# A change to a kernel

A Trainium2 kernel in raw Bass. Each change is traced through the code before it is run; then its result is given, and at the end why.

## The inputs

The reference program's inputs, by name, type and shape:

~~~text
x: float32 [2, 2048, 512]
cond_1024: float32 [2, 512]
L0_cond_Wm: float32 [512, 3072]
L0_cond_bm: float32 [3072]
L0_cond_Lam_re: float32 [128]
L0_cond_Lam_im: float32 [128]
L0_cond_B_re: float32 [128, 512]
L0_cond_B_im: float32 [128, 512]
L0_cond_C_re: float32 [512, 128]
L0_cond_C_im: float32 [512, 128]
L0_cond_D_diag: float32 [512]
L0_cond_log_step: float32 [128]
L0_cond_Wc: float32 [512, 1024]
L0_cond_bc: float32 [1024]
L0_cond_W1: float32 [512, 2048]
L0_cond_b1: float32 [2048]
L0_cond_W2: float32 [2048, 512]
L0_cond_b2: float32 [512]
L1_cond_ln_g: float32 [512]
L1_cond_ln_b: float32 [512]
L1_cond_Wg: float32 [512, 512]
L1_cond_bg: float32 [512]
L1_cond_Wb: float32 [512, 512]
L1_cond_bb: float32 [512]
L1_cond_Wqkv: float32 [1536, 512]
L1_cond_bqkv: float32 [1536]
L1_cond_Wp: float32 [512, 512]
L1_cond_bp: float32 [512]
L1_cond_W1: float32 [2048, 512]
L1_cond_b1: float32 [2048]
L1_cond_W2: float32 [512, 2048]
L1_cond_b2: float32 [512]
~~~

## The kernel

This version passes the check below. Parts that the changes do not touch are left out, as marked.

~~~python
import concourse.bass as bass
from concourse import mybir
from contextlib import ExitStack
B, L, D = 2, 2048, 512
OPERAND_STEP = 128
P = 128
KT = D // P
FF = 2048
FT = FF // P
HEADS, HD = 16, 32
HG = P // HD
NG = HEADS // HG
CH = 512
NCH = L // CH
TT = CH // P
# ... lines 16 to 22 left out
V_GAIN_A, V_SHIFT_A, V_GAIN_F, V_SHIFT_F, V_GAIN_1, V_SHIFT_1, V_GATE_A, V_GATE_F = range(8)
NV, NVC = 8, 7
# ... lines 25 to 46 left out
def ln_inverse(dve, root, mean2, var, inv, off, chain, at):
# ... lines 48 to 50 left out
    dve.wait_ge(chain, at + 2)
    dve.tensor_tensor(off[:, :], off[:, :], var[:, :], ALU.mult).then_inc(chain, 1)
    dve.wait_ge(chain, at + 3)
    dve.tensor_scalar(off[:, :], off[:, :], -0.5, 1.5, ALU.mult, ALU.add).then_inc(chain, 1)
    dve.wait_ge(chain, at + 4)
    dve.tensor_tensor(inv[:, :], inv[:, :], off[:, :], ALU.mult).then_inc(chain, 1)
    dve.wait_ge(chain, at + 5)
    dve.scalar_tensor_tensor(out=off[:, :], in0=mean2[:, :], scalar=-0.5, in1=inv[:, :], op0=ALU.mult, op1=ALU.mult).then_inc(chain, 1)
def wqkv_rows(a):
    return a["L1_cond_Wqkv"].rearrange("(m p j) k -> j p m k", p=P, j=3)
def prep_stage(nc, sb, sem, psum, a, ident, columns, s5, x, wgb, lent, vec_dram):
    wm = lent[:5] + [s5["y_first"]]
# ... lines 63 to 71 stand in the diff
    b_bar = sb("b_bar", [P, 2, D])
    tmp = sb("prep_tmp", [P, D])
    scr = sb("prep_scr", [P, 64])
    pow2 = sb("prep_pow2", [P, 1], I32)
    u, u_hi, u_lo, norm, prod, gate = (s5[n] for n in ("u", "u_hi0", "u_lo0", "norm", "prod", "gate"))
    c_in = [u[n][:, :].rearrange("d (k q) -> d k q", q=P) for n in range(2)]
    stats, moment = s5["stats"], s5["moment"]
    var, root, rough, square, inv, off = (s5[n] for n in ("var", "root", "rough", "square", "inv", "off"))
    ld_lam, ld_b, ld_cd, ld_cond, ld_row, ld_wc, ld_wgb = (sem(f"prep_ld_{n}") for n in ("lam", "b", "cd", "cond", "row", "wc", "wgb"))
    ld_wm = [sem(f"prep_ld_wm{n}") for n in range(2)]
    ident_ready = sem("ident_ready")
    cond_tp, cond_ready = sem("cond_tp"), sem("cond_ready")
    sec_ready, rows_copied = sem("sec_ready"), sem("rows_copied")
    gb_tp, gb_ready = sem("gb_tp"), sem("gb_ready")
# ... lines 86 to 100 stand in the diff
    def rows(v, n):
        return v.rearrange("(o n d) -> o n d", o=1, n=n)
    with nc.Block() as block:
        @block.sync
        def _(sp):
            def load_wm(n):
                sp.dma_start(wm[n][:, :, :], a["L0_cond_Wm"].rearrange("(k p) n -> p k n", p=P)[:, :, n * D:(n + 1) * D]).then_inc(ld_wm[n // 4], 16)
            sp.dma_start(cond[:, :], a["cond_1024"]).then_inc(ld_cond, 16)
            for n, name in enumerate(("Lam_re", "Lam_im", "log_step")):
# ... lines 110 to 112 left out
            for n, name in enumerate(("B_re", "B_im")):
                sp.dma_start(b_in[:, n, :], a["L0_cond_" + name]).then_inc(ld_b, 16)
            for n in range(2, 4):
                load_wm(n)
# ... lines 117 to 124 stand in the diff
            sp.dma_start(d_rows[:, :], a["L0_cond_D_diag"].rearrange("(k p) -> k p", p=P)).then_inc(ld_cd, 16)
            sp.dma_start(x[1][:, :, :], a["x"][1, 0:CH].rearrange("(t p) d -> p t d", p=P)).then_inc(ld_x[1], 16)
            for n, name in enumerate(("Wg", "Wb")):
                sp.dma_start(wgb[n][:, :, :], a["L1_cond_" + name].rearrange("(m p) k -> p m k", p=P)).then_inc(ld_wgb, 16)
            for n in range(4, 6):
# ... lines 130 to 153 stand in the diff
        @block.tensor
        def _(pe):
            def project(group):
                for k in range(KT):
# ... lines 158 to 173 stand in the diff
                mm = pe.transpose(psum[:, SMALL, k * B:(k + 1) * B], cond[:, k * P:(k + 1) * P], ident[0:B, 0:B])
            mm.then_inc(cond_tp, 1)
            pe.wait_ge(cond_ready, 1)
# ... lines 177 to 179 left out
            for part in range(2):
                for k in range(KT):
                    mm = pe.transpose(psum[:, BOTH + part, k * P:(k + 1) * P], b_bar[:, part, k * P:(k + 1) * P], ident[:, :])
                mm.then_inc(b_tp, 1)
            pe.wait_ge(ld_cd, 48)
            pe.transpose(psum[:, SECOND, 0:KT], d_rows[:, :], ident[0:KT, 0:KT]).then_inc(d_tp, 1)
            for n in range(2):
                for k in range(KT):
# ... lines 188 to 222 stand in the diff
                act.wait_ge(sec_ready, group + 1)
                act.activation(out, projection(group, n), ACT.Identity, bias=plus).then_inc(rows_copied, 1)
# ... lines 225 to 276 stand in the diff
            def link(instruction):
                done[0] += 1
                instruction.then_inc(chain, 1)
                dve.wait_ge(chain, done[0])
            used = [0]
            def col():
                used[0] += 1
                return scr[:, used[0] - 1:used[0]]
# ... lines 285 to 300 left out
            def sine_cosine(sine, cosine, x):
# ... lines 302 to 312 left out
                link(dve.tensor_scalar(j, j, MAGIC, None, ALU.subtract))
# ... lines 314 to 321 left out
                link(dve.scalar_tensor_tensor(out=sine, in0=s, scalar=q, in1=sine, op0=ALU.mult, op1=ALU.add))
                link(dve.tensor_tensor(cosine, s, t, ALU.mult))
                link(dve.scalar_tensor_tensor(out=cosine, in0=c, scalar=q, in1=cosine, op0=ALU.mult, op1=ALU.subtract))
# ... lines 325 to 337 stand in the diff
            link(dve.tensor_tensor(mag, lr, lr, ALU.mult))
            link(dve.scalar_tensor_tensor(out=mag, in0=li, scalar=li, in1=mag, op0=ALU.mult, op1=ALU.add))
            link(dve.reciprocal(mag, mag))
            link(dve.tensor_tensor(u, l_im, li, ALU.mult))
            link(dve.scalar_tensor_tensor(out=u, in0=l_re, scalar=lr, in1=u, op0=ALU.mult, op1=ALU.add))
            link(dve.tensor_tensor(c_re, u, mag, ALU.mult))
            link(dve.tensor_tensor(w, l_re, li, ALU.mult))
            link(dve.scalar_tensor_tensor(out=w, in0=l_im, scalar=lr, in1=w, op0=ALU.mult, op1=ALU.subtract))
            link(dve.tensor_tensor(c_im, w, mag, ALU.mult))
            dve.wait_ge(ld_b, 32)
            link(dve.tensor_scalar(tmp[:, :], b_in[:, 1, :], c_im, None, ALU.mult))
            link(dve.scalar_tensor_tensor(out=b_bar[:, 0, :], in0=b_in[:, 0, :], scalar=c_re, in1=tmp[:, :], op0=ALU.mult, op1=ALU.subtract))
# ... lines 350 to 360 left out
            def invert(c):
# ... lines 362 to 364 left out
                dve.scalar_tensor_tensor(out=square[:, :], in0=rough[:, :], scalar=-0.5, in1=rough[:, :], op0=ALU.mult, op1=ALU.mult).then_inc(inverse, 1)
                dve.wait_ge(inverse, INVERSE * c + 2)
                dve.tensor_tensor(square[:, :], square[:, :], var[:, :], ALU.mult).then_inc(inverse, 1)
                dve.wait_ge(inverse, INVERSE * c + 3)
                wait_count(dve, norm_ready, TT * c)
                dve.scalar_tensor_tensor(out=inv[:, :], in0=square[:, :], scalar=1.5, in1=rough[:, :], op0=ALU.add, op1=ALU.mult).then_inc(inverse, 1)
                dve.wait_ge(inverse, INVERSE * c + 4)
                dve.scalar_tensor_tensor(out=off[:, :], in0=moment[:, :, 0], scalar=-1.0, in1=inv[:, :], op0=ALU.mult, op1=ALU.mult).then_inc(inverse, 1)
            moments(0)
            invert(0)
            for n in range(2):
# ... lines 376 to 411 stand in the diff
    y, norm = ahead["y"], ahead["norm"]
    gate, turned = ahead["gate"], ahead["aux"]
    c_hi, c_lo = ([sb(f"s5_c_{part}{b}", [P, 2, D], F32R) for b in range(B)] for part in ("hi", "lo"))
    d_hi, d_lo = ([sb(f"s5_d_{part}{b}", [P, KT, P], F32R) for b in range(B)] for part in ("hi", "lo"))
    d_gated, stats, moment = s5["d_gated"], s5["stats"], s5["moment"]
    var, root, rough, square, inv, off = (s5[n] for n in ("var", "root", "rough", "square", "inv", "off"))
    u, prod = s5["u"], s5["prod"]
    u_hi, u_lo = ([s5[f"u_{part}0"], sb(f"u_{part}1", [P, KT, CH], F32R), ahead[f"u_{part}"]] for part in ("hi", "lo"))
    state = [sb(f"state{b}", [P, 2, CH]) for b in range(B)]
    s_hi, s_lo = ([sb(f"s_{part}{b}", [P, 2, CH], F32R) for b in range(B)] for part in ("hi", "lo"))
    x_ld, (y_ld, y_st) = s5["x_ld"], ([sem(f"s5_{n}{b}") for b in range(B)] for n in ("y_ld", "y_st"))
    whi_ready, wlo_dve, small_ld, w_ld = (ahead[n] for n in ("whi_ready", "wlo_dve", "small_ld", "w_ld"))
    w1_ld, y_first_ld, start = sem("s5_w1_ld"), sem("s5_y_first_ld"), sem("s5_start")
    chi_ready, clo_ready, dg_ready, dhi_ready, dlo_ready = (sem(f"s5_{n}") for n in ("chi", "clo", "dg", "dhi", "dlo"))
    stat, aggregated, var_ready, root_ready, inverse = (s5[n] for n in ("stat", "aggregated", "var_ready", "root_ready", "inverse"))
    norm_ready, tr_ready, u_ready, ulo_ready, cg_ready = (s5[n] for n in ("norm_ready", "tr_ready", "u_ready", "ulo_ready", "cg_ready"))
# ... lines 428 to 433 stand in the diff
        return x[c % B] if c < STEPS else y_first
    def rows(dram, c):
        at = c % B * L + c // B * CH
        return dram.rearrange("b l d -> (b l) d")[at:at + CH].rearrange("(t p) d -> p t d", p=P)
    def sync(sp):
        def load_x(c):
            sp.wait_ge(norm_ready, TT * (c - 1))
            sp.dma_start(x[c % B][:, :, :], rows(a["x"], c)).then_inc(x_ld[c % B], 16)
# ... lines 442 to 450 left out
        for piece, tile in enumerate(w1_stage[:2]):
            sp.dma_start(tile[:, :, :], a["L0_cond_W1"].rearrange("(k p) f -> p k f", p=P)[:, :, piece * D:(piece + 1) * D]).then_inc(w1_ld, 16)
        for c in range(STEPS):
# ... lines 454 to 457 left out
            if c == B + 1:
                sp.dma_start(y_first[:, :, :], rows(y_dram, 0)).then_inc(y_first_ld, 16)
            if c == STEPS - 1:
                sp.wait_ge(wlo_dve, 1)
# ... lines 462 to 467 stand in the diff
            pe.wait_ge(norm_ready, TT * (c + 1))
# ... lines 469 to 477 stand in the diff
            for k in range(KT):
                pe.wait_ge(ulo_ready, KT * c + k + 1)
                for n in range(2):
                    mm = split_matmuls(nc, psum[:, BU + 2 * (c % B) + n, :], s5["b_hi"][:, k, n * P:(n + 1) * P],
                                       s5["b_lo"][:, k, n * P:(n + 1) * P], u_hi[c % NU][:, k, :], u_lo[c % NU][:, k, :], k == 0, k == KT - 1)
            mm.then_inc(bu_ready, 1)
        def project_out(c, ts):
            b = c % B
            for t in ts:
# ... lines 487 to 497 left out
                for k in range(KT):
                    mm = split_matmuls(nc, out[:, k * P:(k + 1) * P], u_hi[c % NU][:, k, tok], u_lo[c % NU][:, k, tok],
                                       d_hi[b][:, k, :], d_lo[b][:, k, :], False, k == KT - 1)
# ... lines 501 to 506 stand in the diff
            turn(c + 1, (2, 3))
            if c > 0:
                project_out(c - 1, range(1, TT))
        project_out(STEPS - 1, range(TT))
    def scalar(act):
        def take_root(c):
            act.wait_ge(var_ready, c + 1)
            act.activation(root[:, :], var[:, :], ACT.Sqrt).then_inc(root_ready, 1)
        def normalise(c):
            act.wait_ge(inverse, INVERSE * (c + 1))
# ... lines 517 to 520 left out
        def modulate(c):
            gain, shift = (columns[:, v, :, c % B] for v in ((V_GAIN_A, V_SHIFT_A) if c < STEPS else (V_GAIN_F, V_SHIFT_F)))
# ... lines 523 to 530 left out
        def split_state(c):
            for n in range(2):
# ... lines 533 to 535 left out
                act.activation(s_hi[c % B][:, n, :], state[c % B][:, n, :], ACT.Copy).then_inc(shi_ready, 1)
        for b in range(B):
            for n in range(2):
                act.wait_ge(cg_ready, 2 * b + n + 1)
                act.activation(c_hi[b][:, n, :], prod[:, 2 * b + n, :], ACT.Copy).then_inc(chi_ready, 1)
        normalise(1)
# ... lines 542 to 548 stand in the diff
            if c == STEPS - 2:
                act.wait_ge(norm_ready, TT * STEPS)
                act.wait_ge(w1_ld, 32)
                act.activation(ahead["w1_hi"][:, :, :], w1_stage[0][:, :, :], ACT.Copy).then_inc(whi_ready, 1)
    def vector(dve):
# ... lines 554 to 568 left out
        def invert(c):
# ... lines 570 to 573 left out
            dve.wait_ge(inverse, INVERSE * c + 2)
            dve.tensor_tensor(square[:, :], square[:, :], var[:, :], ALU.mult).then_inc(inverse, 1)
            dve.wait_ge(inverse, INVERSE * c + 3)
            if c > 0:
                dve.wait_ge(norm_ready, TT * c)
            dve.scalar_tensor_tensor(out=inv[:, :], in0=square[:, :], scalar=1.5, in1=rough[:, :], op0=ALU.add, op1=ALU.mult).then_inc(inverse, 1)
            dve.wait_ge(inverse, INVERSE * c + 4)
            dve.scalar_tensor_tensor(out=off[:, :], in0=moment[:, :, 0], scalar=-1.0, in1=inv[:, :], op0=ALU.mult, op1=ALU.mult).then_inc(inverse, 1)
        def add_rows(c, t):
            b = c % B
            if t == 0:
# ... lines 585 to 590 stand in the diff
            dve.wait_ge(dg_ready, B)
            for b in range(B):
                for k in range(KT):
                    dve.tensor_scalar(d_hi[b][:, k, :], ident[:, :], d_gated[:, b, k:k + 1], None, ALU.mult).then_inc(dhi_ready, 1)
            for b in range(B):
                for k in range(KT):
                    dve.wait_ge(dhi_ready, KT * b + k + 1)
                    dve.scalar_tensor_tensor(out=d_lo[b][:, k, :], in0=ident[:, :], scalar=d_gated[:, b, k:k + 1],
                                             in1=d_hi[b][:, k, :].bitcast(F32), op0=ALU.mult, op1=ALU.subtract).then_inc(dlo_ready, 1)
# ... lines 600 to 604 left out
        for c in range(STEPS):
# ... lines 606 to 616 left out
            for n, (v, table) in enumerate(((re, cos), (im, sin), (im, cos), (re, sin))):
                dve.tensor_tensor(prod[:, n, :], v, table[:, :], ALU.mult).then_inc(prod_ready, 1)
            dve.wait_ge(prod_ready, 4 * (c + 1))
            for n, out in enumerate((re, im)):
                dve.wait_ge(turned_ready, 2 * c + n + 1)
                dve.tensor_tensor_scan(out, decay[:, :], turned[:, n, :], state[b][:, n, CH - 1:CH], ALU.mult, ALU.add).then_inc(scan_ready, 1)
# ... lines 623 to 625 left out
            for n, (v, table) in enumerate(((re, cos), (im, sin), (im, cos), (re, sin))):
                dve.tensor_tensor(prod[:, n, :], v, table[:, :], ALU.mult).then_inc(back_ready, 1)
# ... lines 628 to 633 stand in the diff
        def turn(c):
            for n, op in enumerate((ALU.add, ALU.subtract)):
# ... lines 636 to 639 left out
        def turn_back(c):
            for n, op in enumerate((ALU.subtract, ALU.add)):
# ... lines 642 to 650 left out
        def split_state(c):
            for n in range(2):
                pool.wait_ge(shi_ready, 2 * c + n + 1)
                pool.tensor_tensor(s_lo[c % B][:, n, :], state[c % B][:, n, :], s_hi[c % B][:, n, :].bitcast(F32), ALU.subtract).then_inc(slo_ready, 1)
# ... lines 655 to 660 left out
    def finished(engine):
        engine.wait_ge(cy_ready, TT * STEPS)
# ... lines 663 to 668 stand in the diff
        engine.wait_ge(ulo_ready, KT * (STEPS + 1))
    return {"sync": sync, "tensor": tensor, "scalar": scalar, "vector": vector, "gpsimd": gpsimd,
            "finished": finished, "stored": stored, "first_input": first_input}
def ffn_stage(nc, sb, sem, psum, a, ident, columns, state_space, ahead, w1_middle, later, stage, y_first, vec_dram, y_dram, z_dram):
# ... lines 673 to 682 left out
    norm = ahead["norm"]
# ... lines 684 to 689 left out
    root, inv, off, mean2, var, diff = (sb(f"ffn_ln_{n}", [P, TT]) for n in ("root", "inv", "off", "mean2", "var", "diff"))
    u_hi, u_lo, b1_rows = ahead["u_hi"], ahead["u_lo"], ahead["b1_rows"]
# ... lines 692 to 698 left out
    gate_ld, b1_tp, consts = (sem(f"ffn_{n}") for n in ("gate_ld", "b1_tp", "consts"))
    whi_pool, wlo_pool = sem("ffn_whi_pool"), sem("ffn_wlo_pool")
    stat, root_ready, ln_chain, norm_ready = (sem(f"ffn_{n}") for n in ("stat", "root", "ln_chain", "norm"))
    tr_ready, uhi_ready, u_ready, ulo_ready = (sem(f"ffn_{n}") for n in ("tr", "uhi", "u", "ulo"))
# ... lines 703 to 705 left out
    ACC, H, TR = 0, 4, 6
# ... lines 707 to 726 left out
        tile, before = held(w, p)
# ... lines 728 to 849 left out
        def back(i, b, following, last=False):
# ... lines 851 to 864 left out
    def scalar(act):
# ... lines 866 to 880 left out
        def split(i, b):
            c = 2 * i + b
            for k in range(KT):
                act.wait_ge(tr_ready, KT * c + k + 1)
                act.wait_ge(ulo_ready, KT * c + k + 1)
                gain, shift = (V_GAIN_1, V_SHIFT_1) if isinstance(i, int) and i == NCH else (V_GAIN_F, V_SHIFT_F)
                act.activation(u[k % 2][:, :], psum[:, TR + k % 2, :], ACT.Identity, scale=columns[:, gain, k, b:b + 1],
                               bias=columns[:, shift, k, b:b + 1]).then_inc(u_ready, 1)
# ... lines 889 to 900 left out
        def back(i, b, nxt, last=False):
# ... lines 902 to 972 left out
        def back(i, b, nxt, last=False):
# ... lines 974 to 1062 left out
def load_max_rows(sp, queries, neg_rows, signal):
    row = queries[3 * HD:3 * HD + 1, :, :].bitcast(F32).rearrange("o h (t r i) -> o (h t) r i", r=4, i=32)
    for r in range(4):
        sp.dma_start(row[:, :, r, :], neg_rows[32 * r:32 * r + HG * TT, :].bitcast(F32)).then_inc(signal, 16)
def qkv_stage(nc, sb, sem, psum, a, ident, columns, feed, ahead, w1_middle, later, wq, rows_0, first, z_dram, sum_dram, q_dram, k_dram, v_dram):
# ... lines 1068 to 1078 left out
    norm = sb("qkv_norm", [P, TT, D])
    u_hi, u_lo = ([ahead[f"u_{n}"], sb(f"qkv_u_{n}1", [P, KT, CH], F32R)] for n in ("hi", "lo"))
    u = [sb(f"qkv_u{n}", [P, CH]) for n in range(2)]
    stats = sb("qkv_stats", [P, TT, 6])
    root, inv, off, mean2, var, diff = (sb(f"qkv_ln_{n}", [P, TT]) for n in ("root", "inv", "off", "mean2", "var", "diff"))
# ... lines 1084 to 1096 left out
    stat, root_ready, ln_chain, norm_ready = (sem(f"qkv_{n}") for n in ("stat", "root", "ln_chain", "norm"))
    tr_ready, uhi_ready, u_ready, ulo_ready = (sem(f"qkv_{n}") for n in ("tr", "uhi", "u", "ulo"))
    o_ready, ohi_ready, olo_ready = sem("qk_ready"), sem("qk_hi_ready"), sem("qk_lo_ready")
    v_ready, v_copied = sem("v_ready"), sem("v_copied")
    TR, QK, V = 0, 4, 2
# ... lines 1102 to 1221 left out
        def take_root(c):
            act.wait_ge(stat, MOMENT_STEPS * (c + 1))
            act.activation(root[:, :], var[:, :], ACT.Sqrt).then_inc(root_ready, 1)
# ... lines 1225 to 1336 left out
def attention_stage(nc, sb, sem, psum, a, ident, spare, wp, later, first, q_dram, k_dram, v_dram, att_dram):
    R = 3 * HD
# ... lines 1339 to 1342 left out
    NPROB, NPAIR, NQ = 6, 5, 3
# ... lines 1344 to 1363 left out
    rows = sb("att_rows", [HG * TT, P], F32R)
# ... lines 1365 to 1367 left out
    inv = sb("den_inverse", [P, CH // HD])
# ... lines 1369 to 1442 left out
        for row in range(3):
# ... lines 1444 to 1630 left out
    def vector(dve):
# ... lines 1632 to 1658 left out
        def gather(g):
            count = GROUPS[g][0] // PAIRS
            dve.wait_ge(sums_ready, g + 1)
            slot = ring_slot()
# ... lines 1663 to 1670 left out
        def split_weight(k):
            slot = ring_slot()
# ... lines 1673 to 1768 left out
def project_stage(nc, sb, sem, psum, a, attention, later, vec_dram, att_dram, sum_dram, out):
# ... lines 1770 to 1774 left out
    gain = [sb(f"gain{b}", [P, D]) for b in range(B)]
    shift = [sb(f"shift{b}", [P, D]) for b in range(B)]
# ... lines 1777 to 1785 left out
    rough, inv = ([sb(f"p_{n}{b}", [P, TT]) for b in range(B)] for n in ("rough", "inv"))
# ... lines 1787 to 1790 left out
    var_ready, root_ready, inverse = sem("p_var_ready"), sem("p_root_ready"), sem("p_inverse")
# ... lines 1792 to 1794 left out
    INVERSE = 4
# ... lines 1796 to 1812 left out
        for previous, at in zip([None] + order, order):
# ... lines 1814 to 1852 left out
    def scalar(act):
        def take_root(count):
            act.wait_ge(var_ready, count + 1)
            act.activation(root[:, :], var[:, :], ACT.Sqrt).then_inc(root_ready, 1)
# ... lines 1857 to 1860 left out
        def move(i, b, tiles=range(TT)):
# ... lines 1862 to 1886 left out
    def vector(dve):
# ... lines 1888 to 1893 left out
        def scale(i, b, t):
# ... lines 1895 to 1960 left out
        def finish(i, b, tiles=range(TT)):
# ... lines 1962 to 1973 left out
def cond_seq_kernel(nc, a, out):
    with ExitStack() as whole:
        used = []
        def sem(name):
            used.append(nc.alloc_semaphore(name))
            return used[-1]
        def scope(stack):
            def sb(name, shape, dtype=F32):
                return stack.enter_context(nc.sbuf_tensor(name, list(shape), dtype))
            return sb
        psum = whole.enter_context(nc.psum_tensor("psum", [P, 8, CH], F32))
        sb = scope(whole)
        ident = sb("ident", [P, P])
        columns = sb("columns", [P, NVC, KT, B])
# ... lines 1988 to 1990 left out
        vec_dram = scratch("vec_rows", [NV, B, D])
# ... lines 1992 to 2000 left out
        v_st = [nc.alloc_semaphore(f"v_st{n}") for n in range(2)]
# ... lines 2002 to 2008 left out
        with ExitStack() as block_0:
            first = {**first_tiles(scope(block_0)), "v_st": v_st}
        with ExitStack() as weights:
            keep = scope(weights)
            w1_stage = [raw_weight] + [keep(f"w1_stage{n}", [P, KT, D]) for n in (1, 2)]
# ... lines 2014 to 2020 left out
            lent = [tile[:, :, :] for tile in y + [ahead["norm"]] + lent]
            with ExitStack() as state_space:
                own = scope(state_space)
                s5 = {n: own(f"s5_{n}", [P, CH]) for n in ("cos", "sin", "decay")}
# ... lines 2025 to 2028 left out
                s5.update({n: own(f"ln_{n}", [P, TT]) for n in ("var", "root", "rough", "square", "inv", "off")})
                own("s5_pad", [P, OPERAND_STEP - 3 * HD])
                s5["u"] = [own(f"u{n}", [P, CH]) for n in range(2)]
                for part in ("hi", "lo"):
# ... lines 2033 to 2039 stand in the diff
                    prep_stage(nc, scope(stage), sem, psum, a, ident, columns, s5, x, w1_stage[1:], lent, vec_dram)
                ahead.update({n: sem(f"ahead_{n}") for n in ("whi_ready", "wlo_dve", "small_ld")})
                ahead["w_ld"] = [sem(f"ahead_w_ld{n}") for n in range(2)]
                with ExitStack() as stage:
                    one = s5_stage(nc, scope(stage), sem, psum, a, ident, columns, s5, x, ahead, w1_stage, y_first, vec_dram, y_dram)
            with ExitStack() as pieces:
# ... lines 2046 to 2048 left out
                with ExitStack() as stage:
                    two = ffn_stage(nc, scope(stage), sem, psum, a, ident, columns, one, ahead, w1_middle, later, w1_stage, y_first,
# ... lines 2051 to 2054 left out
            with nc.Block() as block:
                @block.sync
                def _(sp):
# ... lines 2058 to 2060 left out
                def _(pe):
# ... lines 2062 to 2064 left out
                def _(act):
# ... lines 2066 to 2068 left out
                def _(dve):
# ... lines 2070 to 2072 left out
                def _(pool):
# ... lines 2074 to 2087 left out
        with ExitStack() as stage:
            five = project_stage(nc, scope(stage), sem, psum, a, four, later, vec_dram, att_dram, sum_dram, out)
            with nc.Block() as block:
                @block.sync
                def _(sp):
# ... lines 2093 to 2095 left out
                def _(pe):
# ... lines 2097 to 2099 left out
                def _(act):
# ... lines 2101 to 2103 left out
                def _(dve):
# ... lines 2105 to 2107 left out
                def _(pool):
# ... lines 2109 to 2128 left out
~~~

## The check

Each version is built for the chip and then run in the instruction-level simulator with its race detector on. The run must end, and the outputs must be finite and agree with the reference within bounds. A version can fail by a data race, a semaphore race, a deadlock, NaN or inf, wrong values, a read of memory that it has not written, or a refusal by the build. The simulator fills memory that was never written with NaN and refuses most reads of bytes that still belong to an earlier tile.

## Change 1, to the kernel above

~~~diff
--- before.py
+++ after.py
@@ -63,9 +63,10 @@
     wc = [s5["raw_weight"], sb("wc", [P, KT, D])]
     cond = sb("cond", [B, D])
     cond_t = sb("cond_t", [P, KT, B])
-    ln_gb = sb("ln_gb", [B, 2, D])
     mod = sb("mod", [B, 10, D])
-    vec = sb("vec", [B, NV, D])
+    vec = sb("vec", [B, 3, D])
+    table = sb("prep_table", [P, 4, CH // 2])
+    late, radius = s5["late"], sb("radius", [P, 1])
     d_rows = sb("d_rows", [KT, P])
     lam = sb("lam", [P, 3])
     b_in = sb("b_in", [P, 2, D])
@@ -86,15 +87,16 @@
     d_tp, d_copied = sem("d_tp"), sem("d_copied")
     chain = sem("prep_chain")
     bbar_ready, c_tp, b_tp, c_copied, b_hi, b_lo = (sem(n) for n in ("bbar_ready", "c_tp", "b_tp", "c_copied", "prep_b_hi", "prep_b_lo"))
-    vec_ready, col_tp, col_ready = sem("vec_ready"), sem("col_tp"), sem("col_ready")
-    gate_stored, vec_stored, ld_x = sem("gate_stored"), sem("vec_stored"), [sem(f"prep_ld_x{b}") for b in range(B)]
-    gate_ld, x_ld = s5["gate_ld"], s5["x_ld"]
+    vectors_tp, vectors_ready, angle_ready, table_ready = (sem(n) for n in ("vectors_tp", "vectors_ready", "angle_ready", "table_ready"))
+    gate_stored, ld_x = sem("gate_stored"), [sem(f"prep_ld_x{b}") for b in range(B)]
+    gate_ld, x_ld, late_ld = s5["gate_ld"], s5["x_ld"], s5["late_ld"]
     stat, aggregated, var_ready, root_ready, inverse = (s5[n] for n in ("stat", "aggregated", "var_ready", "root_ready", "inverse"))
     norm_ready, tr_ready, u_ready, ulo_ready, cg_ready = (s5[n] for n in ("norm_ready", "tr_ready", "u_ready", "ulo_ready", "cg_ready"))
     TURNED, BOTH, FIRST, THIRD, SMALL, SECOND, COLS = 0, 2, 4, 5, 6, 7, 64
     GROUPS = ((0, 1, 2, 3), (8, 9), (4, 5, 6, 7))
     BANK = (FIRST, THIRD, SECOND)
     INVERSE = 5
+    GAIN, SHIFT, GATE = range(3)
     def projection(group, n):
         at = GROUPS[group].index(n) * 32
         return psum[at:at + B, BANK[group], :]
@@ -117,8 +119,6 @@
             for b in range(B):
                 for at, n, name in ((0, 6, "L0_cond_bm"), (6, 2, "L0_cond_bc"), (8, 1, "L1_cond_bg"), (9, 1, "L1_cond_bb")):
                     sp.dma_start(mod[b:b + 1, at:at + n, :], rows(a[name], n)).then_inc(ld_row, 16)
-                for at, name in enumerate(("L1_cond_ln_g", "L1_cond_ln_b")):
-                    sp.dma_start(ln_gb[b:b + 1, at:at + 1, :], rows(a[name], 1)).then_inc(ld_row, 16)
             sp.dma_start(x[0][:, :, :], a["x"][0, 0:CH].rearrange("(t p) d -> p t d", p=P)).then_inc(ld_x[0], 16)
             for n, name in enumerate(("C_re", "C_im")):
                 sp.dma_start(c_in[n], a["L0_cond_" + name].rearrange("(k d) p -> d k p", d=P)).then_inc(ld_cd, 16)
@@ -130,24 +130,40 @@
                 load_wm(n)
             for n in range(2):
                 sp.dma_start(wc[n][:, :, :], a["L0_cond_Wc"].rearrange("(k p) n -> p k n", p=P)[:, :, n * D:(n + 1) * D]).then_inc(ld_wc, 16)
-            sp.wait_ge(rows_copied, 4)
-            sp.dma_start(vec_dram[V_GATE_A], vec[:, V_GATE_A, :]).then_inc(gate_stored, 16)
+            sp.wait_ge(rows_copied, 3)
+            sp.dma_start(vec_dram[V_GATE_A], vec[:, GATE, :]).then_inc(gate_stored, 16)
             sp.wait_ge(gate_stored, 16)
             for b in range(B):
                 sp.dma_start(gate[b][:, :], vec_dram[V_GATE_A, b:b + 1, :].broadcast_to((P, D))).then_inc(gate_ld, 16)
             sp.wait_ge(norm_ready, TT)
             sp.dma_start(x[0][:, :, :], a["x"][0, CH:2 * CH].rearrange("(t p) d -> p t d", p=P)).then_inc(x_ld[0], 16)
-            sp.wait_ge(vec_ready, 1)
-            sp.dma_start(vec_dram[0:V_GATE_A].rearrange("v b d -> b v d"), vec[:, 0:V_GATE_A, :]).then_inc(vec_stored, 16)
-            sp.dma_start(vec_dram[V_GATE_F], vec[:, V_GATE_F, :]).then_inc(vec_stored, 16)
+            sp.wait_ge(gb_tp, 2 * KT)
+            for b in range(B):
+                for at, name in ((2, "L1_cond_ln_g"), (3, "L1_cond_ln_b")):
+                    sp.dma_start(late[32 + b:33 + b, at:at + 1, :], rows(a[name], 1)).then_inc(late_ld, 16)
             sp.wait_ge(gate_ld, 16 * B)
-            sp.wait_ge(vec_stored, 32)
         @block.gpsimd
         def _(pool):
             pool.memset(ident[:, :], 0.0).then_inc(ident_ready, 1)
             pool.wait_ge(ident_ready, 1)
             pool.affine_select(out=ident[:, :], in_=ident[:, :], compare_op=ALU.not_equal, fill=1.0, base=0,
                                pattern=[[-1, P]], channel_multiplier=1).then_inc(ident_ready, 1)
+            cos, sin, decay, tables = s5["cos"], s5["sin"], s5["decay"], 2
+            pool.memset(decay[:, :], 1.0).then_inc(table_ready, 1)
+            pool.wait_ge(angle_ready, 1)
+            pool.wait_ge(table_ready, 1)
+            pool.tensor_scalar(decay[:, :], decay[:, :], radius[:, :], None, ALU.mult).then_inc(table_ready, 1)
+            s = 1
+            while s < CH:
+                w_re, w_im = cos[:, s - 1:s], sin[:, s - 1:s]
+                for n, (v, w) in enumerate(((cos, w_re), (sin, w_im), (cos, w_im), (sin, w_re))):
+                    pool.tensor_scalar(table[:, n, 0:s], v[:, 0:s], w, None, ALU.mult).then_inc(table_ready, 1)
+                pool.wait_ge(table_ready, tables + 4)
+                pool.tensor_tensor(cos[:, s:2 * s], table[:, 0, 0:s], table[:, 1, 0:s], ALU.subtract).then_inc(table_ready, 1)
+                pool.tensor_tensor(sin[:, s:2 * s], table[:, 2, 0:s], table[:, 3, 0:s], ALU.add).then_inc(table_ready, 1)
+                pool.wait_ge(table_ready, tables + 6)
+                tables += 6
+                s *= 2
             for k in range(KT):
                 pool.wait_ge(u_ready, 2 * (k + 1))
                 pool.tensor_tensor(u_lo[:, k, :], u[k % 2][:, :], u_hi[:, k, :].bitcast(F32), ALU.subtract).then_inc(ulo_ready, 1)
@@ -158,16 +174,10 @@
                     for n in GROUPS[group]:
                         w = wm[n] if n < 6 else (wc[n - 6] if n < 8 else wm[n - 8])
                         pe.matmul(projection(group, n), cond_t[:, k, :], w[:, k, :], start=(k == 0), stop=False)
-                pe.wait_ge(ld_row, 16 * 6 * B)
+                pe.wait_ge(ld_row, 16 * 4 * B)
                 for n in GROUPS[group]:
                     mm = pe.matmul(projection(group, n), ident[0:B, 0:B], mod[:, n, :], start=False, stop=True)
                 mm.then_inc(sec_ready, 1)
-            def turn_vectors(vectors):
-                for v in vectors:
-                    for k in range(KT):
-                        at = COLS + (v * KT + k) * B
-                        mm = pe.transpose(psum[:, SMALL, at:at + B], vec[:, v, k * P:(k + 1) * P], ident[0:B, 0:B])
-                mm.then_inc(col_tp, 1)
             pe.wait_ge(ident_ready, 2)
             pe.wait_ge(ld_cond, 16)
             for k in range(KT):
@@ -188,35 +198,40 @@
                     mm = pe.transpose(psum[:, TURNED + n, k * P:(k + 1) * P], c_in[n][:, k, :], ident[:, :])
                 mm.then_inc(c_tp, 1)
             pe.wait_ge(rows_copied, 3)
-            turn_vectors((V_GAIN_A, V_SHIFT_A, V_GATE_A))
-            pe.wait_ge(norm_ready, TT)
-            pe.wait_ge(c_copied, 2)
-            pe.wait_ge(ld_wgb, 32)
-            pe.wait_ge(b_hi, 2)
-            pe.wait_ge(b_lo, 2)
-            for j in range(2 * KT):
-                if j % 2 == 0:
-                    k = j // 2
-                    if k >= 2:
-                        pe.wait_ge(u_ready, 2 * (k - 1))
-                    for t in range(TT):
-                        mm = pe.transpose(psum[:, TURNED + k % 2, t * P:(t + 1) * P], norm[:, t, k * P:(k + 1) * P], ident[:, :])
-                    mm.then_inc(tr_ready, 1)
+            for v in range(3):
+                for k in range(KT):
+                    at = COLS + (v * KT + k) * B
+                    mm = pe.transpose(psum[:, SMALL, at:at + B], vec[:, v, k * P:(k + 1) * P], ident[0:B, 0:B])
+            mm.then_inc(vectors_tp, 1)
+            def turn_gb(j):
                 if j >= 2:
                     pe.wait_ge(gb_ready, j - 1)
                 for m in range(KT):
                     mm = pe.transpose(psum[:, BOTH + j % 2, m * P:(m + 1) * P],
                                       wgb[j // KT][:, m, (j % KT) * P:(j % KT + 1) * P], ident[:, :])
                 mm.then_inc(gb_tp, 1)
+            pe.wait_ge(ld_wgb, 32)
+            pe.wait_ge(b_hi, 2)
+            pe.wait_ge(b_lo, 2)
+            turn_gb(0)
+            turn_gb(1)
+            pe.wait_ge(norm_ready, TT)
+            pe.wait_ge(c_copied, 2)
+            for k in range(KT):
+                if k >= 2:
+                    pe.wait_ge(u_ready, 2 * (k - 1))
+                for t in range(TT):
+                    mm = pe.transpose(psum[:, TURNED + k % 2, t * P:(t + 1) * P], norm[:, t, k * P:(k + 1) * P], ident[:, :])
+                mm.then_inc(tr_ready, 1)
+                if k < KT - 1:
+                    turn_gb(2 * k + 2)
+                    turn_gb(2 * k + 3)
             pe.wait_ge(gb_ready, 2 * KT)
             project(1)
             pe.wait_ge(ld_wm[1], 32)
             pe.wait_ge(ld_wc, 32)
             pe.wait_ge(d_copied, 1)
             project(2)
-            pe.wait_ge(vec_ready, 1)
-            pe.wait_ge(col_ready, 2)
-            turn_vectors(range(V_GAIN_F, V_GATE_A))
         @block.scalar
         def _(act):
             def take_row(group, n, out, plus):
@@ -225,52 +240,47 @@
             def take_root(c):
                 act.wait_ge(var_ready, c + 1)
                 act.activation(root[:, :], var[:, :], ACT.Sqrt).then_inc(root_ready, 1)
-            def take_columns(first, last):
-                at = [COLS + v * KT * B for v in (first, last + 1)]
+            def take_columns(first, last, v):
+                at = [COLS + n * KT * B for n in (v, v + last + 1 - first)]
                 act.activation(columns[:, first:last + 1, :, :], psum[:, SMALL, at[0]:at[1]].rearrange("p (v k b) -> p v k b", k=KT, b=B),
-                               ACT.Copy).then_inc(col_ready, 1)
+                               ACT.Copy).then_inc(vectors_ready, 1)
             act.wait_ge(cond_tp, 1)
             act.activation(cond_t[:, :, :], psum[:, SMALL, 0:KT * B].rearrange("p (k b) -> p k b", b=B), ACT.Copy).then_inc(cond_ready, 1)
-            take_row(0, 0, vec[:, V_SHIFT_A, :], 0.0)
-            take_row(0, 1, vec[:, V_GAIN_A, :], 1.0)
-            take_row(0, 2, vec[:, V_GATE_A, :], 0.0)
-            take_row(0, 3, mod[:, 3, :], 0.0)
+            take_row(0, 0, vec[:, SHIFT, :], 0.0)
+            take_row(0, 1, vec[:, GAIN, :], 1.0)
+            take_root(0)
+            take_row(0, 2, vec[:, GATE, :], 0.0)
             for n in range(2):
                 act.wait_ge(b_tp, n + 1)
                 act.activation(s5["b_hi"][:, :, n * P:(n + 1) * P], psum[:, BOTH + n, :].rearrange("p (k s) -> p k s", s=P),
                                ACT.Copy).then_inc(b_hi, 1)
-            take_root(0)
+            act.wait_ge(inverse, INVERSE)
+            for t in range(TT):
+                act.activation(norm[:, t, :], x[0][:, t, :], ACT.Identity, scale=inv[:, t:t + 1], bias=off[:, t:t + 1]).then_inc(norm_ready, 1)
             for n, times in enumerate((2.0, -2.0)):
                 act.wait_ge(c_tp, n + 1)
                 act.activation(s5["c"][:, n, :], psum[:, TURNED + n, :], ACT.Copy, scale=times).then_inc(c_copied, 1)
-            act.wait_ge(inverse, INVERSE)
-            for t in range(TT):
-                act.activation(norm[:, t, :], x[0][:, t, :], ACT.Identity, scale=inv[:, t:t + 1], bias=off[:, t:t + 1]).then_inc(norm_ready, 1)
-            act.wait_ge(col_tp, 1)
-            take_columns(V_GAIN_A, V_SHIFT_A)
-            take_columns(V_GATE_A, V_GATE_A)
-            act.wait_ge(col_ready, 2)
+            act.wait_ge(vectors_tp, 1)
+            take_columns(V_GAIN_A, V_SHIFT_A, GAIN)
+            take_columns(V_GATE_A, V_GATE_A, GATE)
+            take_root(1)
+            act.wait_ge(vectors_ready, 2)
             act.wait_ge(c_copied, 2)
-            take_root(1)
             gain, shift = columns[:, V_GAIN_A, :, 0], columns[:, V_SHIFT_A, :, 0]
-            for j in range(2 * KT):
-                if j % 2 == 0:
-                    k = j // 2
-                    act.wait_ge(tr_ready, k + 1)
-                    if k >= 2:
-                        act.wait_ge(ulo_ready, k - 1)
-                    act.activation(u[k % 2][:, :], psum[:, TURNED + k % 2, :], ACT.Identity, scale=gain[:, k:k + 1], bias=shift[:, k:k + 1]).then_inc(u_ready, 1)
-                    act.activation(u_hi[:, k, :], psum[:, TURNED + k % 2, :], ACT.Identity, scale=gain[:, k:k + 1], bias=shift[:, k:k + 1]).then_inc(u_ready, 1)
-                act.wait_ge(gb_tp, j + 1)
-                act.activation(wm[j // KT][:, j % KT, :], psum[:, BOTH + j % 2, :], ACT.Copy).then_inc(gb_ready, 1)
+            for k in range(KT):
+                act.wait_ge(tr_ready, k + 1)
+                if k >= 2:
+                    act.wait_ge(ulo_ready, k - 1)
+                act.activation(u[k % 2][:, :], psum[:, TURNED + k % 2, :], ACT.Identity, scale=gain[:, k:k + 1], bias=shift[:, k:k + 1]).then_inc(u_ready, 1)
+                act.activation(u_hi[:, k, :], psum[:, TURNED + k % 2, :], ACT.Identity, scale=gain[:, k:k + 1], bias=shift[:, k:k + 1]).then_inc(u_ready, 1)
+            act.wait_ge(gb_tp, 2 * KT)
+            take_row(0, 3, late[0:B, 3, :], 0.0)
             for n in (8, 9):
-                take_row(1, n, mod[:, n, :], 0.0)
-            take_row(2, 4, mod[:, 4, :], 1.0)
-            take_row(2, 6, mod[:, 6, :], 1.0)
-            take_row(2, 7, mod[:, 7, :], 0.0)
-            take_row(2, 5, vec[:, V_GATE_F, :], 0.0)
-            act.wait_ge(col_tp, 2)
-            take_columns(V_GAIN_F, V_SHIFT_1)
+                take_row(1, n, late[32:32 + B, n - 8, :], 0.0)
+            take_row(2, 4, late[0:B, 0, :], 1.0)
+            take_row(2, 6, late[0:B, 1, :], 1.0)
+            take_row(2, 7, late[0:B, 2, :], 0.0)
+            take_row(2, 5, late[64:64 + B, 0, :], 0.0)
         @block.vector
         def _(dve):
             done = [0]
@@ -325,13 +335,15 @@
             x_in = s5["x"]
             cos, sin, decay = s5["cos"], s5["sin"], s5["decay"]
             dve.wait_ge(ld_lam, 48)
-            dt, x, r, l_re, l_im, c_re, c_im, mag, u, w = (col() for _ in range(10))
+            r = radius[:, :]
+            dt, x, l_re, l_im, c_re, c_im, mag, u, w = (col() for _ in range(9))
             lr, li = lam[:, 0:1], lam[:, 1:2]
             exponential(dt, lam[:, 2:3])
             link(dve.tensor_tensor(x, lr, dt, ALU.mult))
             exponential(r, x)
             link(dve.tensor_tensor(x, li, dt, ALU.mult))
             sine_cosine(sin[:, 0:1], cos[:, 0:1], x)
+            dve.sem_inc(angle_ready, 1)
             link(dve.tensor_tensor(l_re, r, cos[:, 0:1], ALU.mult))
             link(dve.tensor_tensor(l_im, r, sin[:, 0:1], ALU.mult))
             link(dve.tensor_scalar(l_re, l_re, 1.0, None, ALU.subtract))
@@ -376,36 +388,25 @@
                 dve.wait_ge(b_hi, n + 1)
                 dve.tensor_tensor(s5["b_lo"][:, :, n * P:(n + 1) * P], psum[:, BOTH + n, :].rearrange("p (k s) -> p k s", s=P),
                                   s5["b_hi"][:, :, n * P:(n + 1) * P].bitcast(F32), ALU.subtract).then_inc(b_lo, 1)
+            def take_gb(j):
+                dve.wait_ge(gb_tp, j + 1)
+                dve.tensor_copy(wm[j // KT][:, j % KT, :], psum[:, BOTH + j % 2, :]).then_inc(gb_ready, 1)
+            dve.wait_ge(sec_ready, 1)
+            take_gb(0)
+            take_gb(1)
             dve.wait_ge(d_tp, 1)
             dve.tensor_copy(s5["d"][:, :], psum[:, SECOND, 0:KT]).then_inc(d_copied, 1)
             moments(1)
+            take_gb(2)
+            take_gb(3)
             invert(1)
-            dve.memset(decay[:, :], 1.0).then_inc(chain, 1)
-            done[0] += 1
-            dve.wait_ge(chain, done[0])
-            link(dve.tensor_scalar(decay[:, :], decay[:, :], r, None, ALU.mult))
-            s = 1
-            while s < CH:
-                w_re, w_im = cos[:, s - 1:s], sin[:, s - 1:s]
-                link(dve.tensor_scalar(tmp[:, 0:s], sin[:, 0:s], w_im, None, ALU.mult))
-                link(dve.scalar_tensor_tensor(out=cos[:, s:2 * s], in0=cos[:, 0:s], scalar=w_re, in1=tmp[:, 0:s], op0=ALU.mult, op1=ALU.subtract))
-                link(dve.tensor_scalar(tmp[:, 0:s], sin[:, 0:s], w_re, None, ALU.mult))
-                link(dve.scalar_tensor_tensor(out=sin[:, s:2 * s], in0=cos[:, 0:s], scalar=w_im, in1=tmp[:, 0:s], op0=ALU.mult, op1=ALU.add))
-                s *= 2
-            dve.wait_ge(ld_row, 16 * 6 * B)
-            dve.wait_ge(rows_copied, 6)
-            link(dve.tensor_tensor(vec[:, V_GAIN_1, :], mod[:, 8, :], ln_gb[:, 0, :], ALU.mult))
-            link(dve.tensor_tensor(mod[:, 8, :], mod[:, 8, :], ln_gb[:, 1, :], ALU.mult))
-            link(dve.tensor_tensor(vec[:, V_SHIFT_1, :], mod[:, 8, :], mod[:, 9, :], ALU.add))
+            for j in range(KT, 2 * KT):
+                take_gb(j)
             dve.wait_ge(gate_ld, 16 * B)
             dve.wait_ge(c_copied, 2)
             for b in range(B):
                 for n in range(2):
                     dve.tensor_tensor(prod[:, 2 * b + n, :], s5["c"][:, n, :], gate[b][:, :], ALU.mult).then_inc(cg_ready, 1)
-            dve.wait_ge(rows_copied, 10)
-            link(dve.tensor_tensor(vec[:, V_GAIN_F, :], mod[:, 6, :], mod[:, 4, :], ALU.mult))
-            link(dve.tensor_tensor(mod[:, 7, :], mod[:, 7, :], mod[:, 4, :], ALU.mult))
-            dve.tensor_tensor(vec[:, V_SHIFT_F, :], mod[:, 7, :], mod[:, 3, :], ALU.add).then_inc(vec_ready, 1)
 def s5_stage(nc, sb, sem, psum, a, ident, columns, s5, x, ahead, w1_stage, y_first, vec_dram, y_dram):
     STEPS = B * NCH
     NU, INVERSE = 3, 5
@@ -428,6 +429,9 @@
     bu_ready, prod_ready, turned_ready, scan_ready = (sem(f"s5_{n}") for n in ("bu", "prod", "turned", "scan"))
     back_ready, state_ready, shi_ready, slo_ready = (sem(f"s5_{n}") for n in ("back", "state", "shi", "slo"))
     cy_ready, y_ready = sem("s5_cy"), sem("s5_y")
+    late, late_ld = s5["late"], s5["late_ld"]
+    vec_ready, vec_stored, col_tp, col_ready, late_made = (sem(n) for n in ("vec_ready", "vec_stored", "col_tp", "col_ready", "late_made"))
+    LATE_ROWS, LATE_TURN = 2, 4
     cos, sin, decay = s5["cos"], s5["sin"], s5["decay"]
     TR, BU, CY = 0, 2, 6
     def chunk_in(c):
@@ -462,6 +466,11 @@
                 sp.dma_start(w1_stage[0][:, :, :], a["L0_cond_W2"].rearrange("(f p) d -> p f d", p=P)[:, 0:KT, :]).then_inc(w_ld[0], 16)
             if c > 0:
                 store(c - 1)
+            if c == LATE_TURN:
+                sp.wait_ge(vec_ready, 1)
+                sp.dma_start(vec_dram[V_GATE_F], late[64:64 + B, 0, :]).then_inc(vec_stored, 16)
+                sp.dma_start(vec_dram[V_GAIN_1], late[32:32 + B, 2, :]).then_inc(vec_stored, 16)
+                sp.dma_start(vec_dram[V_SHIFT_1], late[32:32 + B, 3, :]).then_inc(vec_stored, 16)
         store(STEPS - 1)
     def tensor(pe):
         def turn(c, ks):
@@ -469,9 +478,19 @@
             for k in ks:
                 if KT * c + k >= 2:
                     pe.wait_ge(u_ready, 2 * (KT * c + k - 1))
+                if c == LATE_TURN + 1 and k == 1:
+                    pe.wait_ge(col_ready, 1)
                 for t in range(TT):
                     mm = pe.transpose(psum[:, TR + k % 2, t * P:(t + 1) * P], norm[:, t, k * P:(k + 1) * P], ident[:, :])
                 mm.then_inc(tr_ready, 1)
+        def turn_vectors(c):
+            pe.wait_ge(vec_ready, 1)
+            pe.wait_ge(u_ready, 2 * KT * (c + 1))
+            for n, (row, slot) in enumerate(((0, 1), (0, 2), (32, 2), (32, 3))):
+                for k in range(KT):
+                    at = (n * KT + k) * B
+                    mm = pe.transpose(psum[:, TR + 1, at:at + B], late[row:row + B, slot, k * P:(k + 1) * P], ident[row:row + B, row:row + B])
+            mm.then_inc(col_tp, 1)
         def project_in(c):
             if c >= B:
                 pe.wait_ge(back_ready, 4 * (c - 1))
@@ -501,6 +520,8 @@
                 mm.then_inc(cy_ready, 1)
         for c in range(STEPS):
             project_in(c)
+            if c == LATE_TURN:
+                turn_vectors(c)
             turn(c + 1, (0, 1))
             if c > 0:
                 project_out(c - 1, (0,))
@@ -542,7 +563,13 @@
         for c in range(STEPS):
             if c + 2 <= STEPS:
                 take_root(c + 2)
+            if c == LATE_TURN:
+                act.wait_ge(col_tp, 1)
+                act.activation(columns[:, V_GAIN_F:V_SHIFT_1 + 1, :, :],
+                               psum[:, TR + 1, 0:4 * KT * B].rearrange("p (v k b) -> p v k b", k=KT, b=B), ACT.Copy).then_inc(col_ready, 1)
             modulate(c + 1)
+            if c == LATE_TURN:
+                act.wait_ge(col_ready, 1)
             if c + 2 <= STEPS:
                 normalise(c + 2)
             split_state(c)
@@ -585,6 +612,19 @@
                 dve.wait_ge(y_ld[b], 16 * (c // B + 1))
             dve.wait_ge(cy_ready, TT * c + t + 1)
             dve.tensor_tensor(y[b][:, t, :], psum[:, CY + t % 2, :], y[b][:, t, :], ALU.add).then_inc(y_ready, 1)
+        def make_vectors():
+            scale_f, scale_c, shift_c, shift_f = (late[0:B, n, :] for n in range(4))
+            gamma, beta, ln_g, ln_b = (late[32:32 + B, n, :] for n in range(4))
+            dve.wait_ge(late_ld, 32 * B)
+            dve.tensor_tensor(scale_c, scale_c, scale_f, ALU.mult).then_inc(late_made, 1)
+            dve.tensor_tensor(shift_c, shift_c, scale_f, ALU.mult).then_inc(late_made, 1)
+            dve.tensor_tensor(ln_g, gamma, ln_g, ALU.mult).then_inc(late_made, 1)
+            dve.tensor_tensor(ln_b, gamma, ln_b, ALU.mult).then_inc(late_made, 1)
+            dve.wait_ge(late_made, 4)
+            dve.tensor_tensor(shift_c, shift_c, shift_f, ALU.add).then_inc(late_made, 1)
+            dve.tensor_tensor(ln_b, ln_b, beta, ALU.add).then_inc(late_made, 1)
+            dve.wait_ge(late_made, 6)
+            dve.sem_inc(vec_ready, 1)
         def gate_outputs():
             for b in range(B):
                 dve.tensor_tensor(d_gated[:, b, :], s5["d"][:, :], columns[:, V_GATE_A, :, b], ALU.mult).then_inc(dg_ready, 1)
@@ -628,6 +668,8 @@
             if c > 0:
                 for t in range(1, TT):
                     add_rows(c - 1, t)
+            if c == LATE_ROWS:
+                make_vectors()
         for t in range(TT):
             add_rows(STEPS - 1, t)
     def gpsimd(pool):
@@ -663,6 +705,7 @@
         engine.wait_ge(y_ready, TT * STEPS)
         engine.wait_ge(shi_ready, 2 * STEPS)
         engine.wait_ge(slo_ready, 2 * STEPS)
+        engine.wait_ge(vec_stored, 48)
     def stored(engine, b):
         engine.wait_ge(y_st[b], 16 * NCH)
     def first_input(engine):
@@ -2033,7 +2076,8 @@
                     s5[f"u_{part}0"] = own(f"u_{part}0", [P, KT, CH], F32R)
                 s5["prod"] = own("prod", [P, 4, CH])
                 s5.update({"norm": ahead["norm"], "gate": ahead["gate"], "x": x, "y_first": y_first, "raw_weight": raw_weight})
-                s5["gate_ld"], s5["x_ld"] = sem("s5_gate_ld"), [sem(f"s5_x_ld{b}") for b in range(B)]
+                s5["gate_ld"], s5["x_ld"], s5["late_ld"] = sem("s5_gate_ld"), [sem(f"s5_x_ld{b}") for b in range(B)], sem("late_ld")
+                s5["late"] = w1_stage[2]
                 s5.update({n: sem(f"s5_{n}") for n in ("stat", "aggregated", "var_ready", "root_ready", "inverse",
                                                        "norm_ready", "tr_ready", "u_ready", "ulo_ready", "cg_ready")})
                 with ExitStack() as stage:
~~~

### Trace

1. Diff in order.
- Tiles: `ln_gb` goes; `vec` 8 to 3 rows; `table` [P,4,256] and `radius` arrive; `late` is `w1_stage[2]`, which is also `wgb[1]`.
- Semaphores: `vectors_tp`, `vectors_ready`, `angle_ready`, `table_ready`, `late_ld`; `vec_ready`, `vec_stored`, `col_tp`, `col_ready` move to s5, with `late_made`.
- Sync: 4 row loads per batch, gate store at `rows_copied` 3, ln rows into `late` after `gb_tp` 8.
- Pool: builds cos, sin and decay.
- PE: `ld_row` 128; vectors to bank 6; `turn_gb` on banks 2/3, norm on 0/1.
- Scalar: reordered; late rows into `late`.
- Vector: takes gb copies; table and row products go.
- s5: `make_vectors` at c=2, stores and `turn_vectors` at c=4 through bank 1, `finished` waits 48.

2. Space and names. Per partition `ln_gb` frees 4 KiB and `vec` 10 KiB; `table` costs 4 KiB and `radius` 4 bytes. The stage shrinks. Six more semaphore names arrive net; the total is in unseen code.

3. Row loads. Each b issues 4 loads, so 8 x 16 = 128, equal to `16 * 4 * B`. All later uses of the ln rows go through `late_ld`: 4 loads x 16 = 64 = `32 * B`.

4. Are `late` bytes still Wb when overwritten? `turn_gb` runs j=0,1, then 2..7 after k=0,1,2. `gb_tp` 8 means all eight read `wgb`. Sync waits `gb_tp` 2*KT before the DMAs, and scalar waits the same before `take_row(0, 3, late[0:B, 3, :])`. The DMAs write partitions 32-33 slots 2,3; scalar writes 32-33 slots 0,1, partitions 0-1 slots 0..3, partitions 64-65 slot 0. These are disjoint.

5. Group 0 row 3 now stays in bank 4, partition 96, until late. In prep, the other PE writes go to banks 0-3, 5, 6, 7. Nothing overwrites bank 4.

6. `vec` rows. The first three `take_row` calls give `rows_copied` 3; sync and PE wait 3. Columns: at = 64 + v*8, so 64..88. `take_columns(0,1,0)` reads 64:80, `take_columns(6,6,2)` reads 80:88. Matches GAIN, SHIFT, GATE.

7. Does vector overwrite `wm[0]` too early? `dve.wait_ge(sec_ready, 1)` follows project(0), which read it. Scalar writes norm, possibly a lent weight, after `take_row` on group 0, so project(0) is over as well.

8. Banks 2/3: `turn_gb(0)` waits `b_hi` 2 and `b_lo` 2. `turn_gb(2)` waits `gb_ready` 1, `turn_gb(7)` waits 6. Vector reads bank j%2 after `gb_tp` j+1. Banks 0/1: norm transposes wait `c_copied` 2; k=2 waits `u_ready` 2. Each engine pair that shares one of these banks is ordered by waits.

9. Deadlock in prep? Scalar's early `take_root(0)` needs `var_ready` 1 from moments(0). The printed vector path before that waits on loads and its chain; `b_hi` comes afterwards. PE `turn_gb(4)` needs `gb_ready` 3, after moments(1); `turn_gb(6)` needs `take_gb(4)`, after invert(1), which needs `take_root(1)`, which needs `vectors_tp`, issued by PE before any `turn_gb`. No cycle in the printed lines; the moments body is left out.

10. Pool tables. `angle_ready` comes from a bare `sem_inc`, which alone would not prove completion. But `link` waits for `chain` after sine and cosine, so the values have landed. Radius is written earlier by `exponential(r, x)`, whose body is left out. Memset gives 1, decay 2. s=1: four products reach 6, waited; two combines reach 8, waited. Next starts at tables=8. s=256 uses `table[:, n, 0:256]` and writes cos[256:512]; nine trips end at 56. Index j holds angle j+1, so adding s through column s-1 is right. The Trainium skill's GPSIMD reference says consecutive Pool instructions are no barrier between cores; every dependence here has a full-count wait. Vector only reads column 0 concurrently.

11. `make_vectors`. Slots 0..3 at partition 0: scale_f, scale_c, shift_c, shift_f. Old gain was row6*row4, shift row7*row4+row3; new slots 1 and 2 equal them. At 32: gamma, beta, ln_g, ln_b; slots 2 and 3 equal GAIN_1 and SHIFT_1. `late_made` waits 4 then 6 before `vec_ready`. Inputs of each instruction share a quadrant. Scalar's rows are from the prior block; columns already crossed it the same way, so the Block's end must order them, in code not shown.

12. `turn_vectors(4)`. `u_ready` 2*4*5 = 40 frees both TR banks. Output columns 0:32 of bank 1, in order GAIN_F, SHIFT_F, GAIN_1, SHIFT_1, matching columns 2..5. turn(5), k=0 writes bank 0; k=1 waits `col_ready` 1 before bank 1. Scalar waits `col_tp`, copies, and waits `col_ready` after modulate(5); modulate(8) reads V_GAIN_F at c=7.

13. Operands: `late[32:34]` with `ident[32:34, 32:34]` is an identity block at the same start partition. Yet these transposes use row tile 32 and the first ones row tile 0, both to bank 1, with no wait. The Trainium skill's PSUM page warns that writes from different row tiles into one bank and quadrant can collide, silently wrong at 1-2 columns; each write here has 2. On silicon this is an exposed hazard. Whether the simulator checks two PE writes against each other is not shown; functionally their bytes are disjoint and in order.

14. New cycle in s5? PE at turn(5), k=1 now needs scalar past `take_root(6)`, which needs `var_ready` 7. If moments(6) stood behind add_rows(3,0), which needs project_out(3, (0,)), PE would lock. The order is in left-out lines; nothing printed puts it there.

15. DRAM rows: GAIN_F and SHIFT_F are no longer stored. The printed FFN takes them from `columns`. Three stores give 48, waited in `finished`. Where the FFN loads `w1_stage[2]` and gate rows relative to `finished` is left out.

16. Weighing: counts, slots and banks close. The riskiest new access is the write of bank 1 between chunks, closed by `pe.wait_ge(u_ready, 2 * KT * (c + 1))` and `col_ready`. Remaining doubt is the row-tile pair of step 13, then the hidden orders of steps 14 and 15. The forecast is a pass.

Verdict before the run: it passes the check (chance of passing: 70 in 100).

### Result

The version failed with a data race.

~~~text
PsumBankConflict: PSUM bank conflict (core 0): PE WRITE(psum) and the earlier PE WRITE(psum) both use PSUM bank 1, partitions 0-31, and nothing orders them: the earlier instruction is PE instruction #539 and engine PE is only synchronized with PE instructions through #471. PSUM collision: two Tensor Engine matmuls from different row tiles (stationary operands at SBUF partitions 0 and 32, tiling mode 32x128) write the same PSUM bank quadrant (partitions 0-127 and 0-127) without ordering. The PE array runs different row tiles of one tiling mode concurrently; on trn2 this is NRT error 1004 (PSUM_COLLISION) at 4 or more fp32 columns per matmul and silently wrong sums at 1-2 columns.
Prior Instruction I-1720 :  PE Matmult out=[dt.float32@psum_set+526:[[4096, 128], [1, 2]]] in=[dt.float32@ident_set:[[128, 2], [1, 2]], dt.float32@w1_stage2_set+1408:[[2048, 2], [1, 128]]] start_tensor_calc=True stop_tensor_calc=True is_transpose=True tile_size=(32, 128) tile_position=(0, 0) 
Current Instruction I-1721 :  PE Matmult out=[dt.float32@psum_set+528:[[4096, 128], [1, 2]]] in=[dt.float32@ident_set+4128:[[128, 2], [1, 2]], dt.float32@w1_stage2_set+66560:[[2048, 2], [1, 128]]] start_tensor_calc=True stop_tensor_calc=True is_transpose=True tile_size=(32, 128) tile_position=(32, 0) 
~~~

## Trying a fix

Step 13 found this fault: I-1720 and I-1721 are `turn_vectors` transposes from `late` rows 0 and 32, writing adjacent columns of PSUM bank 1. PE must wait for the row-0 transposes to complete before issuing the row-32 ones; `col_tp` can carry that, and scalar then waits for 2.

~~~diff
--- before.py
+++ after.py
@@ -488,4 +488,7 @@
             pe.wait_ge(u_ready, 2 * KT * (c + 1))
             for n, (row, slot) in enumerate(((0, 1), (0, 2), (32, 2), (32, 3))):
+                if n == 2:
+                    mm.then_inc(col_tp, 1)
+                    pe.wait_ge(col_tp, 1)
                 for k in range(KT):
                     at = (n * KT + k) * B
@@ -565,5 +568,5 @@
                 take_root(c + 2)
             if c == LATE_TURN:
-                act.wait_ge(col_tp, 1)
+                act.wait_ge(col_tp, 2)
                 act.activation(columns[:, V_GAIN_F:V_SHIFT_1 + 1, :, :],
                                psum[:, TR + 1, 0:4 * KT * B].rearrange("p (v k b) -> p v k b", k=KT, b=B), ACT.Copy).then_inc(col_ready, 1)
~~~

At `n == 2`, `mm` is the last row-0 transpose, so its completion orders all eight before the first row-32 write. The final increment comes after that wait and brings `col_tp` to 2, which scalar needs before reading all 32 columns. No tile or semaphore is added, and the wait depends only on PE's own work. The remaining risk is a later fault in left-out lines, such as the order around `moments` or the reuse of `w1_stage[2]`. Chance of passing: 85 in 100.

The patched version passed the check.

The run confirms that ordering the row-0 transposes before the row-32 ones is enough for the check; the patched version was not run on a chip. The patch cures the fault: PE waits once, where the row tile changes, and all four row groups still pass through bank 1. It gives up only the overlap of the two row tiles there. No other printed place shows the same switch.

## Why change 1 failed

The deciding rule stands on the Trainium skill's PSUM page: different row tiles may not write one bank × quadrant at the same time, and software must keep them apart. Before the change, `turn_vectors` read only `vec` at partition 0 with `ident[0:B, 0:B]`, so it used a single row tile. A chip is exposed too: at 1-2 columns the result is silently wrong sums. These transposes themselves were not run on a chip.

The trace in hindsight. The forecast was wrong. Step 13 found the very pair: "row tile 32 and the first ones row tile 0, both to bank 1, with no wait". It cited the rule, then set it aside because "Whether the simulator checks two PE writes against each other is not shown; functionally their bytes are disjoint and in order".

Two assumptions went untested. Disjoint bytes do not help, since the rule goes by bank × quadrant. Order of issue does not help either, because different row tiles can run concurrently. The check's list names a data race, not a PSUM bank conflict, but its race detector reported this one and the result counts it as a data race. A pair that breaks a stated ordering rule with no wait should have been taken as the likely failure.

The printed code showed it: `ident[row:row + B, row:row + B]` with row 0 then 32, and one `mm.then_inc(col_tp, 1)` after the whole loop.

Step 16 kept the pair of step 13 as the first remaining doubt, yet named the write of bank 1 between chunks as the riskiest access, closed by `u_ready` and `col_ready`. Those waits order the `turn_vectors` writes against the accesses to bank 1 before and after them, not against each other. The `u_ready` count and the column order of step 12 hold. The patched version passed with the doubts of steps 14 and 15 left as they were, so neither produced a failure in the check.

To carry over. When a change moves small transpose or matmul operands to another start partition, compare the row tiles of successive PE writes into one PSUM bank and quadrant. Where they differ within one tiling mode, look for a wait on the earlier write's completion or an explicit drain; disjoint columns and issue order on the queue do not replace it.
